# A change to a kernel

A Trainium2 kernel in raw Bass. Each change is traced through the code before it is run; then its result is given, and at the end why.

## The inputs

From the reference program:

~~~python
kernel_name = 'mk_vit_tower_d1_tok_img768_r4_4915f4'
~~~

The reference program's inputs, by name, type and shape:

~~~text
x: float32 [4, 3, 64, 64]
L0_tok_W0: float32 [64, 48]
L0_tok_b0: float32 [64]
L0_tok_W1: float32 [64, 192]
L0_tok_b1: float32 [64]
L0_tok_W2: float32 [64, 768]
L0_tok_b2: float32 [64]
L0_tok_Wf: float32 [192, 192]
L0_tok_bf: float32 [192]
L0_tok_idx0: int32 [4096]
L0_tok_idx1: int32 [1024]
L0_tok_idx2: int32 [256]
L0_attn_W_qkv: float32 [2304, 192]
L0_attn_W_out: float32 [192, 768]
L0_ffn_Wr: float32 [192, 8]
L0_ffn_w1: float32 [8, 192, 768]
L0_ffn_w3: float32 [8, 192, 768]
L0_ffn_w2: float32 [8, 768, 192]
L0_ffn_s1: float32 [192, 768]
L0_ffn_s3: float32 [192, 768]
L0_ffn_s2: float32 [768, 192]
~~~

## The kernel

This version passes the check below. Parts that the changes do not touch are left out, as marked.

~~~python
from contextlib import ExitStack
import numpy as np
import concourse.bass as bass
from concourse import mybir
ALU = mybir.AluOpType
ACT = mybir.ActivationFunctionType
AX = mybir.AxisListType
F32 = mybir.dt.float32
F32R = mybir.dt.float32r
I32 = mybir.dt.int32
P = 128
B = 4
CH = 3
GP = 16
EMB = 64
N1, C1 = 1024, 12
N2, C2 = 256, 48
X12 = 8 * B * C1 + 2 * B * C2
TOK = 256
N = B * TOK
NT = N // P
D = 192
KC = 2
TAIL = D - P
DW = P + 2 * TAIL
PLANES = 3
HEADS = 12
DH = 64
INNER = HEADS * DH
PAIRS = HEADS // 2
LOGIT_GAIN = 8.0
EXPERTS = 8
FF = 768
FM = FF // P
CAP = 320
CT = (P, P, CAP - 2 * P)
SLOTS = EXPERTS * CAP
DROPPED = 8192.0
SHARED_CHUNK = 512
RSQRT_START = float(0x5F3759DF)
RW = DW + 2
INIT_ROWS = 5
TRASH = N
LN_EPS = 1e-5
W13 = 2 * FF
def vit_tower(nc, ins, out):
    with ExitStack() as ctx:
        def sem(name):
            return ctx.enter_context(nc.semaphore(name))
        def sb(name, shape, dt=F32, where=ctx):
            return where.enter_context(nc.sbuf_tensor(name, shape, dt))
        slots_in = nc.dram_tensor("slots_in", [SLOTS, RW], F32, kind="Internal").ap()
        bank = ctx.enter_context(nc.psum_tensor("bank", [P, 8, 512], F32))
# ... lines 54 to 83 left out
        tok = ExitStack()
        idx0 = sb("idx0_s", [P, 2 * GP], I32, tok)
        idx12 = sb("idx12_s", [P, N1 + N2], I32, tok)
        patch_no = sb("patch_no", [P, 8 + 2], F32, tok)
# ... lines 88 to 91 left out
        x1p = sb("x1p", [B * C1, N1], F32, tok)
        g0 = sb("g0", [P, 2, GP, B * CH], F32, tok)
        s0 = sb("s0", [P, 2, B, GP * CH], F32, tok)
        s1g = sb("s1g", [P, B, 96], F32, tok)
        s2g = sb("s2g", [P, B, 96], F32, tok)
        w0t = sb("w0t", [GP * CH, EMB], F32, tok)
        w1t = sb("w1t", [96, 2, EMB], F32, tok)
        w2t = sb("w2t", [96, 8, EMB], F32, tok)
# ... lines 100 to 102 left out
        wft = sb("wft", [P, 2, D], F32, tok)
        x0t = sb("x0t", [GP * CH, 2, B, P], F32, tok)
        x1t = sb("x1t", [96, 2, B, 64], F32, tok)
        x2t = sb("x2t", [96, 8, B, 16], F32, tok)
# ... lines 107 to 149 left out
        idx12_in, x12_in = sem("idx12_in"), sem("x12_in")
        g0_in = [sem("g0_in_half0"), sem("g0_in_half1")]
        raw_in = [sem("raw_in_0"), sem("raw_in_1")]
        w2e_in = [sem("w2e_in_0"), sem("w2e_in_1")]
# ... lines 154 to 168 left out
        tok_copied = sem("tok_copied")
        fused = sem("fused")
        h_in = sem("h_in")
        wq_split = sem("wq_split")
        early_zeroed = sem("early_zeroed")
        xn_ready = sem("xn_ready")
# ... lines 175 to 179 left out
        k_ready = sem("k_ready")
        vproj_done = sem("vproj_done")
        v_ready = sem("v_ready")
        scores_done = sem("scores_done")
        max_ready = sem("max_ready")
        exp_done = sem("exp_done")
        norm_done = sem("norm_done")
        pt_done = sem("pt_done")
        pt_ready = sem("pt_ready")
        pv_done = sem("pv_done")
        o_ready = sem("o_ready")
        oproj_done = sem("oproj_done")
        resid_done = sem("resid_done")
        pool_hi = sem("pool_hi")
        pool_lo = sem("pool_lo")
        reg_waited = sem("reg_waited")
        raw_split = sem("raw_split")
        xn2_ready = sem("xn2_ready")
        xs1_ready = sem("xs1_ready")
        x2t_done = sem("x2t_done")
        x2_hi_ready = sem("x2_hi_ready")
        x2_lo_ready = sem("x2_lo_ready")
        wr_split = sem("wr_split")
        logits_done = sem("logits_done")
        lsh_ready = sem("lsh_ready")
        ex_ready = sem("ex_ready")
        topk_ready = sem("topk_ready")
        late_zeroed = sem("late_zeroed")
        sct_done = sem("sct_done")
        sct_copied = sem("sct_copied")
        sc_lo_ready = sem("sc_lo_ready")
        rank_rows = sem("rank_rows")
        rank_read = sem("rank_read")
        slot_ready = sem("slot_ready")
        gu_done = sem("gu_done")
        gate_ready = sem("gate_ready")
        hid_ready = sem("hid_ready")
        xdt_done = sem("xdt_done")
        xd_hi_ready = sem("xd_hi_ready")
        xd_lo_ready = sem("xd_lo_ready")
        ye_done = sem("ye_done")
        ye_copied = sem("ye_copied")
        ys_done = sem("ys_done")
        ys_read = sem("ys_read")
        onehot = we[:].rearrange("p a c n -> p (a c n)")
        STEPS = ["t2", "o2", "i2_0", "i2_1", "t1", "o1", "t0_0", "a_0", "t0_1", "a_1"]
        STEP = {s: i + 1 for i, s in enumerate(STEPS)}
        NPRE = 6
        X2_BANK = (6, 7, 6, 1)
        MSTEPS = [(c, m) for c in range(N // SHARED_CHUNK) for m in range(FM)]
        GROUPS = [(k, g) for k in range(2) for g in range(NT // 4)]
        block = ctx.enter_context(nc.Block())
        @block.sync
        def _(sp):
            sp.dma_start(idx0[:], ins["idx0"]).then_inc(idx_in, 16)
            sp.dma_start(idx12[:], ins["idx12"].broadcast_to((P, N1 + N2))).then_inc(idx12_in, 16)
            sp.dma_start(patch_no[:], ins["patch_no"]).then_inc(idx12_in, 16)
            sp.dma_start(x12[:], ins["x12"]).then_inc(x12_in, 16)
            raw_qkv = raw[:].rearrange("p a c -> p (a c)")[:, 0:KC * 3 * INNER]
            for dst, src in ((ident, "ident"), (w2t, "w2t"), (w1t, "w1t"), (w0t, "w0t"), (i1m, "i1m"), (i2m, "i2m"),
                             (bcat, "bcat"), (wft, "wft"), (tri, "tri"), (iota8, "iota8"), (token_no, "token_no"),
                             (trash_no, "trash_no")):
                sp.dma_start(dst[:], ins[src]).then_inc(consts_in, 16)
            sp.dma_start(wr_raw[:], ins["wr"]).then_inc(wr_in, 16)
            sp.dma_start(raw_qkv, ins["wqkv"]).then_inc(wqkv_in, 16)
            sp.dma_start(wo[:], ins["wo"]).then_inc(wo_in, 16)
            sp.dma_start(w2s[:], ins["w2"][EXPERTS]).then_inc(w2s_in, 16)
            for e in range(2):
                sp.dma_start(w2e[:, e], ins["w2"][e]).then_inc(w2e_in[e], 16)
            sp.wait_ge(empty_ready, 2)
            rows = slots_in.rearrange("(q p r) d -> q p (r d)", p=P, r=INIT_ROWS)
            for q in range(SLOTS // (P * INIT_ROWS)):
                sp.dma_start(rows[q], empty[:].rearrange("p r d -> p (r d)")).then_inc(slots_empty, 16)
            sp.dma_start(out[TRASH:TRASH + CAP].rearrange("(p r) d -> p r d", r=INIT_ROWS),
                         empty[0:CAP // INIT_ROWS, :, 0:D]).then_inc(out_base, 16)
            sp.wait_ge(wq_split, 2)
            sp.dma_start(raw[:, 0], ins["w13"][EXPERTS]).then_inc(raw_in[0], 16)
            sp.dma_start(raw[:, 1], ins["w13"][0]).then_inc(raw_in[1], 16)
            sp.wait_ge(raw_split, 1)
            sp.dma_start(raw[:, 0], ins["w13"][1]).then_inc(raw_in[0], 16)
            sp.wait_ge(scattered, 16 * 2 * NT)
            def load_slots(e, par):
                full = slots_in[bass.ds(e * CAP, 2 * P), :].rearrange("(t p) d -> p t d", p=P)
                sp.dma_start(xd[:, par, 0:2, :], full).then_inc(xd_in[par], 16)
                sp.dma_start(xd[0:CT[2], par, 2, :], slots_in[bass.ds(e * CAP + 2 * P, CT[2]), :]).then_inc(xd_in[par], 16)
            def load_up(e, par):
                sp.wait_ge(raw_split, e + 2)
                sp.dma_start(raw[:, 1 - par], ins["w13"][bass.ds(e + 2, 1)].rearrange("o p c -> (o p) c")).then_inc(raw_in[1 - par], 16)
            def load_down(e, par):
                sp.wait_ge(ye_done, 3 * e + 3)
                sp.dma_start(w2e[:, par], ins["w2"][bass.ds(e + 2, 1)].rearrange("o p m d -> (o p) m d")).then_inc(w2e_in[par], 16)
            load_slots(0, 0)
            load_slots(1, 1)
            for t in range(NT):
                sp.wait_ge(ys_read, t + 1)
                sp.dma_start(out[t * P:(t + 1) * P], h[:, t]).then_inc(out_base, 16)
            load_up(0, 0)
            sp.wait_ge(xd_lo_ready, 1)
            load_slots(2, 0)
            load_up(1, 1)
            load_down(0, 0)
            sp.wait_ge(xd_lo_ready, 2)
            load_slots(3, 1)
            with sp.Fori(1, EXPERTS // 2 - 1) as ee:
                for par in range(2):
                    e = 2 * ee + par
                    load_up(e, par)
                    load_down(e - 1, 1 - par)
                    sp.wait_ge(xd_lo_ready, e + 1)
                    load_slots(e + 2, par)
            load_down(EXPERTS - 3, 1)
        @block.gpsimd
        def _(pool):
            nc.gpsimd.memset(empty[:], 0.0).then_inc(empty_ready, 1)
            pool.wait_ge(idx_in, 16)
            for half in range(2):
                for g in range(GP):
                    c = half * GP + g
                    nc.gpsimd.indirect_dma_start(out=g0[:, half, g, :], out_offset=None, in_=ins["x0"],
                                                 in_offset=bass.IndirectOffsetOnAxis(ap=idx0[:, c:c + 1], axis=0)).then_inc(g0_in[half], 16)
            def split(n, dst):
                src = raw[:, n % 2]
                pool.wait_ge(raw_in[n % 2], 16 * (n // 2 + 1))
                nc.gpsimd.tensor_scalar(dst[:, 0:2].rearrange("p c n -> p (c n)"), src, 1.0, 0.0, ALU.mult, ALU.add).then_inc(pool_hi, 1)
                pool.wait_ge(pool_hi, n + 1)
                nc.gpsimd.tensor_tensor(dst[:, 2], src[:, 0:W13], dst[:, 0].bitcast(F32), ALU.subtract).then_inc(pool_lo, 1)
                pool.wait_ge(pool_lo, n + 1)
                nc.gpsimd.tensor_tensor(dst[TAIL:P, 1], src[TAIL:P, W13:2 * W13], dst[TAIL:P, 1].bitcast(F32), ALU.subtract).then_inc(raw_split, 1)
                pool.wait_ge(raw_split, n + 1)
            pool.wait_ge(g0_in[0], 16 * GP)
            pool.wait_ge(g0_in[1], 16 * GP)
            split(0, ws[:])
            pool.wait_ge(picked, 3)
# ... lines 313 to 327 left out
            def add_rows(e, par, before=None):
                if before is not None:
                    pool.wait_ge(added[1 - par], before)
                for s, rows in enumerate(CT):
                    pool.wait_ge(ye_copied, 3 * e + s + 1)
                    pool.sem_inc(reg_waited, 1)
                    nc.gpsimd.indirect_dma_start(out=out, out_offset=bass.IndirectOffsetOnAxis(ap=wn[0:rows, par, s, 1:2].bitcast(I32), axis=0),
                                                 in_=ye[0:rows, par, s, :], in_offset=None,
                                                 compute_op=ALU.add).then_inc(added[par], 16)
            def next_hi(e, par, landed):
                pool.wait_ge(raw_in[1 - par], 16 * landed)
                pool.wait_ge(gu_done, len(MSTEPS) + FM * e + FM)
                pool.sem_inc(reg_waited, 1)
                nc.gpsimd.tensor_scalar(we[:, par, 0:2].rearrange("p c n -> p (c n)"), raw[:, 1 - par], 1.0, 0.0, ALU.mult, ALU.add).then_inc(pool_hi, 1)
# ... lines 342 to 355 left out
        def _(pe):
            mm = nc.tensor.matmul
            def product(dst, w, x_hi, x_lo):
                mm(dst, w[:, 2], x_hi[:, 0], start=True, stop=False)
                mm(dst, w[:, 0], x_lo[:, 0], start=False, stop=False)
                mm(dst, w[:, 1], x_lo[:, 1], start=False, stop=False)
                mm(dst, w[:, 1], x_hi[:, 1], start=False, stop=False)
                return mm(dst, w[:, 0], x_hi[:, 0], start=False, stop=True)
            def product_by_token(dst, x_hi, x_lo, w):
                mm(dst, x_hi[:, 0], w[:, 2], start=True, stop=False)
                mm(dst, x_lo[:, 0], w[:, 0], start=False, stop=False)
                mm(dst, x_lo[:, 1], w[:, 1], start=False, stop=False)
                mm(dst, x_hi[:, 1], w[:, 1], start=False, stop=False)
                return mm(dst, x_hi[:, 0], w[:, 0], start=False, stop=True)
            pe.wait_ge(x12_split, 2)
            pe.wait_ge(picks, 1)
            for q in range(2):
                for i, part in enumerate((x12_lo, x12_hi)):
                    for k in range(2):
                        at = 8 * B * C1 + (k * B + 2 * q) * C2
                        t = mm(bank[0:2 * C2, 6, q * N2:(q + 1) * N2], part[:, at:at + 2 * C2], onehot[:, 8 * N1 + k * N2:8 * N1 + (k + 1) * N2],
                               start=(i == 0 and k == 0), stop=(i == 1 and k == 1))
            t.then_inc(picked, 1)
# ... lines 379 to 385 left out
            pe.wait_ge(grouped, 1)
            for b in range(B):
                t = nc.tensor.transpose(bank[0:96, 0, b * P:(b + 1) * P], s2g[:, b], ident[:])
            t.then_inc(pe_tok, 1)
            pe.wait_ge(tok_copied, STEP["t2"])
            for g in range(8):
                t = mm(bank[0:EMB, 2, 0:EMB], x2t[:, g].rearrange("p b t -> p (b t)"), w2t[:, g], start=(g == 0), stop=(g == 7))
            t.then_inc(pe_tok, 1)
            pe.wait_ge(tok_copied, STEP["o2"])
            for half in range(2):
                mm(bank[0:EMB, 6 + half, :], o2s[:], i2m[:, half], start=True, stop=True).then_inc(pe_tok, 1)
            pe.wait_ge(picks, 2)
            for half in range(2):
                for i, part in enumerate((x12_lo, x12_hi)):
                    for k in range(8):
                        t = mm(bank[0:B * C1, 4 + half, :], part[:, k * B * C1:(k + 1) * B * C1],
                               onehot[:, k * N1 + half * 512:k * N1 + (half + 1) * 512], start=(i == 0 and k == 0), stop=(i == 1 and k == 7))
                t.then_inc(picked, 1)
            for half in range(2):
                pe.wait_ge(picked_copied, 2 + half)
                for j in range(4 * half, 4 * half + 4):
                    t = nc.tensor.transpose(bank[:, 0, j * B * C1:(j + 1) * B * C1], x1p[:, j * P:(j + 1) * P], ident[0:B * C1, 0:B * C1])
            t.then_inc(turned, 1)
            pe.wait_ge(grouped, 2)
            for b in range(B):
                t = nc.tensor.transpose(bank[0:96, 1, b * P:(b + 1) * P], s1g[:, b], ident[:])
            t.then_inc(pe_tok, 1)
            pe.wait_ge(tok_copied, STEP["t1"])
            for q in range(2):
                for c in range(2):
                    t = mm(bank[:, 3, q * EMB:(q + 1) * EMB], x1t[:, c, 2 * q:2 * q + 2].rearrange("p b t -> p (b t)"), w1t[:, c],
                           start=(c == 0), stop=(c == 1))
            t.then_inc(pe_tok, 1)
            pe.wait_ge(tok_copied, STEP["o1"])
            for half in range(2):
                for q in range(2):
                    mm(bank[EMB:P, 4 + half, q * TOK:(q + 1) * TOK], o1s[:, q], i1m[:, half], start=True, stop=True)
            def turn_half(half):
                pe.wait_ge(grouped_0, half + 1)
                for b in range(B):
                    t = nc.tensor.transpose(bank[0:GP * CH, half, b * P:(b + 1) * P], s0[:, half, b], ident[:])
                t.then_inc(pe_tok, 1)
            def level_0(half):
                pe.wait_ge(tok_copied, STEP[f"t0_{half}"])
                mm(bank[0:EMB, 4 + half, :], w0t[:], x0t[:, half].rearrange("p b t -> p (b t)"),
                   start=True, stop=True).then_inc(pe_tok, 1)
            def fuse(half, b, done):
                dst = bank[:, (2, 6)[half] + b // 2, b % 2 * D:(b % 2 + 1) * D]
                mm(dst, cat_a[:, half, b], wft[:, 0], start=True, stop=False)
                t = mm(dst, cat_b[:, half, b], wft[0:EMB + 1, 1], start=False, stop=True)
                if done:
                    t.then_inc(fused, 1)
            turn_half(0)
            level_0(0)
            pe.wait_ge(tok_copied, STEP["a_0"])
            fuse(0, 0, False)
            fuse(0, 1, True)
            turn_half(1)
            fuse(0, 2, False)
            fuse(0, 3, True)
            level_0(1)
            pe.wait_ge(tok_copied, STEP["a_1"])
            fuse(1, 0, False)
            fuse(1, 1, True)
            fuse(1, 2, False)
            fuse(1, 3, True)
            def turn_x(b):
                pe.wait_ge(xn_ready, b + 1)
                for c in range(KC):
                    for half in range(2):
                        t = nc.tensor.transpose(bank[:, 6, c * TOK + half * P:c * TOK + (half + 1) * P],
                                                xn[:, half, c * P:(c + 1) * P], ident[:])
                t.then_inc(xt_done, 1)
            def project(col):
                product(bank[:, 4, 0:TOK], wq[:, :, col:col + P], xt_hi, xt_lo).then_inc(proj_done, 1)
            def project_q(b, p, first=False):
                if not first:
                    pe.wait_ge(k_ready, PAIRS * b + p)
                if p == 0:
                    pe.wait_ge(xt_lo_ready, b + 1)
                project(p * P)
            def project_k(b, p):
                pe.wait_ge(q_ready, PAIRS * b + p + 1)
                project(INNER + p * P)
            def project_v(side, sh, bk):
                cols = slice(2 * INNER + side * (INNER // 2), 2 * INNER + (side + 1) * (INNER // 2))
                rows = slice(sh * P, (sh + 1) * P)
                product_by_token(bank[:, bk, 0:INNER // 2], xt_hi[:, :, rows], xt_lo[:, :, rows], wq[:, :, cols]).then_inc(vproj_done, 1)
            def scores(b, hd):
                u = HEADS * b + hd
                if hd % 2 == 0:
                    pe.wait_ge(q_ready, PAIRS * b + hd // 2 + 1)
                    pe.wait_ge(k_ready, PAIRS * b + hd // 2 + 1)
                if hd >= 2:
                    pe.wait_ge(exp_done, u - 1)
                for half in range(2):
                    t = mm(bank[:, hd % 2, half * TOK:(half + 1) * TOK], qt[:, hd // 2 % 2, half * P:(half + 1) * P],
                           kz[:, hd // 2 % 2, hd % 2], start=True, stop=True)
                t.then_inc(scores_done, 1)
            def turn_probs(b, hd):
                u = HEADS * b + hd
                pe.wait_ge(norm_done, u + 1)
                if hd >= 2:
                    pe.wait_ge(pt_ready, u - 1)
                for sh in range(2):
                    for half in range(2):
                        t = nc.tensor.transpose(bank[:, 2 + hd % 2, sh * TOK + half * P:sh * TOK + (half + 1) * P],
                                                prob[:, hd % 2, half, sh * P:(sh + 1) * P], ident[:])
                t.then_inc(pt_done, 1)
            def values(b, hd):
                u = HEADS * b + hd
                pe.wait_ge(pt_ready, u + 1)
                if hd == 0:
                    pe.wait_ge(v_ready, 4 * b + 2)
                if hd == HEADS // 2:
                    pe.wait_ge(v_ready, 4 * b + 4)
                if hd % 2 == 0 and hd:
                    pe.wait_ge(o_ready, PAIRS * b + hd // 2)
                rows = slice(hd % 2 * DH, (hd % 2 + 1) * DH)
                for sh in range(2):
                    t = mm(bank[rows, 5, 0:TOK], v[:, sh, hd * DH:(hd + 1) * DH], prob_t[:, hd % 2, sh],
                           start=(sh == 0), stop=(sh == 1))
                t.then_inc(pv_done, 1)
            def project_out(b, half, bk):
                pe.wait_ge(o_ready, PAIRS * b + PAIRS)
                for p in range(PAIRS):
                    t = mm(bank[:, bk, 0:D], ot[:, p, half * P:(half + 1) * P], wo[:, p], start=(p == 0), stop=(p == PAIRS - 1))
                t.then_inc(oproj_done, 1)
            turn_x(0)
            pe.wait_ge(wq_split, 2)
            pe.wait_ge(early_zeroed, 1)
            project_q(0, 0, first=True)
            project_v(0, 0, 7)
            project_k(0, 0)
            pe.wait_ge(xt_lo_ready, 1)
            project_v(0, 1, 6)
            project_q(0, 1)
            pe.wait_ge(wo_in, 16)
            project_k(0, 1)
            scores(0, 0)
            def image(b, last):
                for hd in range(HEADS):
                    if hd < HEADS - 1:
                        scores(b, hd + 1)
                    elif not last:
                        scores(b + 1, 0)
                    if hd < HEADS - 4:
                        (project_k if hd % 2 else project_q)(b, hd // 2 + 2)
                    elif not last:
                        (project_k if hd % 2 else project_q)(b + 1, hd // 2 - 4)
                    elif hd > HEADS - 4:
                        turn_x2(hd - (HEADS - 3))
                    if hd == 3:
                        project_v(1, 1, 7)
                    if hd == 7 and not last:
                        pe.wait_ge(v_ready, 4 * b + 4)
                        turn_x(b + 1)
                    turn_probs(b, hd)
                    if hd == 1:
                        pe.wait_ge(v_ready, 4 * b + 2)
                        project_v(1, 0, 6)
                    if hd > 0:
                        values(b, hd - 1)
                    if hd == 9 and not last:
                        project_v(0, 0, 7)
                    if hd == 10 and not last:
                        project_v(0, 1, 6)
                values(b, HEADS - 1)
                if not last:
                    pe.wait_ge(v_ready, 4 * b + 6)
                else:
                    pe.wait_ge(x2_lo_ready, 3)
                project_out(b, 0, 7)
                project_out(b, 1, 6)
            def turn_x2(q):
                pe.wait_ge(xn2_ready, 2 * q + 2)
                if q == 0:
                    pe.wait_ge(v_ready, 4 * B)
                if q == 2:
                    pe.wait_ge(x2_lo_ready, 1)
                for c in range(KC):
                    for i in range(2):
                        t = nc.tensor.transpose(bank[:, X2_BANK[q], c * TOK + i * P:c * TOK + (i + 1) * P],
                                                xs[:, 0, 2 * q + i, c * P:(c + 1) * P], ident[:])
                t.then_inc(x2t_done, 1)
            with pe.Fori(0, B - 1) as b:
                image(b, False)
            image(B - 1, True)
            def logits(tiles):
                for t in tiles:
                    rows = slice(t * P, (t + 1) * P)
                    x = product_by_token(bank[:, 0, t * EXPERTS:(t + 1) * EXPERTS], x2_hi[:, :, rows], x2_lo[:, :, rows], wr)
                return x
            def hidden(n, weights, m, x_hi, x_lo, cols, w):
                pair = 4 + 2 * (m % 2)
                if not (isinstance(n, int) and n < 2):
                    pe.wait_ge(hid_ready, n - 1)
                for half in range(2):
                    at = half * FF + m * P
                    t = product(bank[:, pair + half, 0:w], weights[:, :, at:at + P], x_hi[:, :, cols], x_lo[:, :, cols])
                t.then_inc(gu_done, 1)
            def shared_hidden(n):
                c, m = MSTEPS[n]
                hidden(n, ws, m, x2_hi, x2_lo, slice(c * SHARED_CHUNK, (c + 1) * SHARED_CHUNK), SHARED_CHUNK)
# ... lines 590 to 613 left out
            for i in range(2 * NT):
# ... lines 615 to 620 left out
                for half in range(2):
                    dst = bank[:, b0 + half, :]
                    cols = slice(half * 512, (half + 1) * 512)
                    mm(dst, oh_t[:, k, t * P:(t + 1) * P], sc_lo[:, cols], start=True, stop=False)
                    x = mm(dst, oh_t[:, k, t * P:(t + 1) * P], sc_hi[:, cols], start=False, stop=True)
                x.then_inc(rank_rows, 1)
                if i % 2 == 1 and n < len(MSTEPS):
# ... lines 628 to 641 left out
            def turn_slots(e, par, first=False):
                if first:
                    pe.wait_ge(ys_read, NT)
                else:
                    pe.wait_ge(xd_lo_ready, e)
                pe.wait_ge(xd_in[par], 32 * (e // 2 + 1) if isinstance(e, int) else 32 * (e_pair[0] + 1))
                for c in range(KC):
                    for s, rows in enumerate(CT):
                        t = nc.tensor.transpose(bank[:, c, s * P:s * P + rows], xd[0:rows, par, s, c * P:(c + 1) * P],
                                                ident[0:rows, 0:rows])
                t.then_inc(xdt_done, 1)
            e_pair = [0]
            def expert(e, par, last):
# ... lines 655 to 664 left out
                for s, rows in enumerate(CT):
# ... lines 666 to 670 left out
                    t.then_inc(ye_done, 1)
            turn_slots(0, 0, first=True)
            e_pair_now = [0]
            expert(0, 0, False)
            expert(1, 1, False)
            with pe.Fori(1, EXPERTS // 2 - 1) as ee:
                e_pair[0] = ee
                e_pair_now[0] = ee
                expert(2 * ee, 0, False)
                expert(2 * ee + 1, 1, False)
            e_pair[0] = e_pair_now[0] = EXPERTS // 2 - 1
            expert(EXPERTS - 2, 0, False)
            expert(EXPERTS - 1, 1, True)
        @block.scalar
        def _(sc):
            fn = nc.scalar.activation
            def copied(step, *ops):
                sc.wait_ge(pe_tok, STEP[step])
                for x in ops:
                    last = x()
                last.then_inc(tok_copied, 1)
            def grouped_rows(dst, src, g):
                return fn(dst.rearrange("p b (g c) -> p g b c", g=g), src.rearrange("p (g b c) -> p g b c", g=g, b=dst.shape[1]), ACT.Copy)
            sc.wait_ge(picked, 1)
            fn(x2p[:].rearrange("p q n -> p (q n)"), bank[0:2 * C2, 6, :], ACT.Copy).then_inc(picked_copied, 1)
            sc.wait_ge(turned, 1)
            for q in range(2):
                x = grouped_rows(s2g[:, 2 * q:2 * q + 2], bank[:, 7, q * 4 * C2:(q + 1) * 4 * C2], 2)
            x.then_inc(grouped, 1)
            copied("t2", lambda: fn(x2t[:].rearrange("p g b t -> p b g t"), bank[0:96, 0, :].rearrange("p (b g t) -> p b g t", b=B, g=8), ACT.Copy))
            copied("o2", lambda: fn(o2s[:], bank[0:EMB, 2, 0:EMB], ACT.Copy))
            sc.wait_ge(consts_in, 16 * 12)
            for half in range(2):
                copied(f"i2_{half}", lambda: fn(cat_b[0:EMB, half].rearrange("p b t -> p (b t)"), bank[0:EMB, 6 + half, :],
                                                ACT.Identity, bias=bcat[0:EMB, 1:2]))
            for half in range(2):
                sc.wait_ge(picked, 2 + half)
                fn(x1p[:, half * 512:(half + 1) * 512], bank[0:B * C1, 4 + half, :], ACT.Copy).then_inc(picked_copied, 1)
            sc.wait_ge(turned, 2)
            grouped_rows(s1g[:], bank[:, 0, 0:8 * B * C1], 8).then_inc(grouped, 1)
            copied("t1", lambda: fn(x1t[:].rearrange("p c b t -> p b c t"), bank[0:96, 1, :].rearrange("p (b c t) -> p b c t", b=B, c=2), ACT.Copy))
            copied("o1", lambda: fn(o1s[:].rearrange("p q e -> p (q e)"), bank[:, 3, 0:2 * EMB], ACT.Copy))
            def copy_half(half):
                copied(f"t0_{half}", lambda: fn(x0t[:, half].rearrange("p b t -> p (b t)"), bank[0:GP * CH, half, :], ACT.Copy))
            def copy_level_0(half):
                copied(f"a_{half}", lambda: fn(cat_a[:, half].rearrange("p b t -> p (b t)"), bank[:, 4 + half, :],
                                               ACT.Identity, bias=bcat[:, 0:1]))
            def copy_h(half, q):
                sc.wait_ge(fused, 2 * half + q + 1)
                fn(h[:].rearrange("p (b i) d -> p i b d", i=2)[:, half, 2 * q:2 * q + 2],
                   bank[:, (2, 6)[half] + q, 0:2 * D].rearrange("p (b d) -> p b d", b=2), ACT.Copy).then_inc(h_in, 1)
            copy_half(0)
            copy_level_0(0)
            copy_h(0, 0)
            copy_half(1)
            copy_h(0, 1)
            copy_level_0(1)
            copy_h(1, 0)
            copy_h(1, 1)
            def copy_x(b):
                sc.wait_ge(xt_done, b + 1)
                fn(xt_hi[:].rearrange("p c t -> p (c t)"), bank[:, 6, :], ACT.Copy).then_inc(xt_hi_ready, 1)
            def copy_q(b, p):
                sc.wait_ge(proj_done, HEADS * b + 2 * p + 1)
                fn(qt[:, p % 2], bank[:, 4, 0:TOK], ACT.Copy, scale=LOGIT_GAIN).then_inc(q_ready, 1)
            def copy_v(n, side, sh, bk):
                sc.wait_ge(vproj_done, n)
                fn(v[:, sh, side * (INNER // 2):(side + 1) * (INNER // 2)], bank[:, bk, 0:INNER // 2], ACT.Copy).then_inc(v_ready, 1)
            def exps(b, hd):
                sc.wait_ge(max_ready, HEADS * b + hd + 1)
                for half in range(2):
                    last = fn(prob[:, hd % 2, half], bank[:, hd % 2, half * TOK:(half + 1) * TOK], ACT.Exp,
                              bias=negmax[:, hd % 2, half:half + 1], accum_out=rowsum[:, hd % 2, half:half + 1])
                last.then_inc(exp_done, 1)
            def copy_probs(b, hd):
                u = HEADS * b + hd
                sc.wait_ge(pt_done, u + 1)
                if hd >= 2:
                    sc.wait_ge(pv_done, u - 1)
                fn(prob_t[:, hd % 2].rearrange("p s t -> p (s t)"), bank[:, 2 + hd % 2, :], ACT.Copy).then_inc(pt_ready, 1)
            def copy_o(b, p):
                sc.wait_ge(pv_done, HEADS * b + 2 * p + 2)
                fn(ot[:, p], bank[:, 5, 0:TOK], ACT.Copy).then_inc(o_ready, 1)
            copy_x(0)
            copy_q(0, 0)
            copy_v(1, 0, 0, 7)
            copy_v(2, 0, 1, 6)
            copy_q(0, 1)
            exps(0, 0)
            def image(b, last):
                for hd in range(HEADS):
                    if hd < HEADS - 1:
                        exps(b, hd + 1)
                    elif not last:
                        exps(b + 1, 0)
                    if hd in (0, 2, 4, 6):
                        copy_q(b, hd // 2 + 2)
                    if hd in (8, 10) and not last:
                        copy_q(b + 1, hd // 2 - 4)
                    if hd > HEADS - 4 and last:
                        copy_x2(hd - (HEADS - 3))
                    if hd == 3:
                        copy_v(4 * b + 4, 1, 1, 7)
                    if hd == 7 and not last:
                        sc.wait_ge(proj_done, HEADS * (b + 1))
                        copy_x(b + 1)
# ... lines 777 to 787 left out
            def copy_x2(q):
                sc.wait_ge(x2t_done, q + 1)
                fn(x2_hi[:, :, q * TOK:(q + 1) * TOK], bank[:, X2_BANK[q], :].rearrange("p (c t) -> p c t", c=KC), ACT.Copy).then_inc(x2_hi_ready, 1)
            with sc.Fori(0, B - 1) as b:
                image(b, False)
            image(B - 1, True)
            def silu(n, m, w):
                sc.wait_ge(gu_done, n + 1)
                if not (isinstance(n, int) and n < 2):
                    sc.wait_ge(hid_ready, n - 1)
                fn(gate[:, m % 2, 0:w], bank[:, 4 + 2 * (m % 2), 0:w], ACT.Silu).then_inc(gate_ready, 1)
            for n in range(NPRE):
                silu(n, MSTEPS[n][1], SHARED_CHUNK)
                if n == 1:
                    copy_x2(3)
                    sc.wait_ge(xn2_ready, NT)
                    fn(xs[:, 1, :, 0:DW], xs[:, 0, :, 0:DW], ACT.Copy).then_inc(xs1_ready, 1)
                if n == 2:
                    sc.wait_ge(lsh_ready, 1)
                    fn(big[1][:], big[0][:], ACT.Exp).then_inc(ex_ready, 1)
            sc.wait_ge(late_zeroed, 3)
            sc.wait_ge(sct_done, 1)
            fn(sc_hi[0:EXPERTS], bank[0:EXPERTS, 0:2, :].rearrange("p a c -> p (a c)"), ACT.Copy).then_inc(sct_copied, 1)
            sc.wait_ge(sct_done, 2)
            fn(oh_t[0:EXPERTS, 0], bank[0:EXPERTS, 2:4, :].rearrange("p a c -> p (a c)"), ACT.Copy).then_inc(sct_copied, 1)
            sc.wait_ge(sct_done, 3)
            fn(oh_t[0:EXPERTS, 1], bank[0:EXPERTS, 0:2, :].rearrange("p a c -> p (a c)"), ACT.Copy).then_inc(sct_copied, 1)
            for n in range(NPRE, len(MSTEPS)):
                silu(n, MSTEPS[n][1], SHARED_CHUNK)
            def split_slots(e):
                sc.wait_ge(xdt_done, e + 1)
                fn(xd_hi[:], bank[:, 0:KC, 0:CAP], ACT.Copy).then_inc(xd_hi_ready, 1)
            def copy_out(e, par, stored=None):
                if stored is not None:
                    sc.wait_ge(added[par], stored)
                for s, rows in enumerate(CT):
                    sc.wait_ge(ye_done, 3 * e + s + 1)
                    fn(ye[0:rows, par, s], bank[0:rows, 2 + (3 * par + s) % 2, 0:D], ACT.Copy,
                       scale=wn[0:rows, par, s, 0:1]).then_inc(ye_copied, 1)
            def expert(e, par, last, stored=None):
                for m in range(FM):
                    silu(len(MSTEPS) + FM * e + m, m, CAP)
                if not last:
                    split_slots(e + 1)
                copy_out(e, par, stored)
# ... lines 833 to 838 left out
            expert(EXPERTS - 2, 0, False, 48 * (EXPERTS // 2 - 1))
            expert(EXPERTS - 1, 1, True, 48 * (EXPERTS // 2 - 1))
        @block.vector
        def _(vec):
# ... lines 843 to 845 left out
            def step(x):
                x.then_inc(dve, 1)
                steps[0] += 1
                vec.wait_ge(dve, offset[0] + steps[0])
# ... lines 850 to 862 left out
            def split_lo(src, dst, cols, signal):
                tt(dst[:, 2, cols], src[:, 0, cols], dst[:, 0, cols].bitcast(F32), ALU.subtract)
                tt(dst[TAIL:P, 1, cols], src[TAIL:P, 1, cols], dst[TAIL:P, 1, cols].bitcast(F32), ALU.subtract).then_inc(signal, 1)
# ... lines 866 to 877 left out
            def regroup(half):
                vec.wait_ge(g0_in[half], 16 * GP)
                nc.vector.tensor_copy(s0[:, half].rearrange("p b (g c) -> p b g c", g=GP),
                                      g0[:, half].rearrange("p g (b c) -> p b g c", b=B)).then_inc(grouped_0, 1)
            def inv_std_steps(m, a, n):
                cols = slice(a, a + n)
                var, y, t, half_v = ve[:, cols], rstd[:, cols], nt1[:, cols], hv[:, cols]
                yield ts(var, m[:, cols, 1], LN_EPS, None, ALU.add)
                yield ts(y.bitcast(I32), var.bitcast(I32), 1, None, ALU.arith_shift_right)
                yield ts(y.bitcast(I32), y.bitcast(I32), -1.0, RSQRT_START, ALU.mult, ALU.add)
                yield ts(half_v, var, -0.5, None, ALU.mult)
                for _ in range(3):
                    yield tt(t, y, y, ALU.mult)
                    yield tt(t, t, half_v, ALU.mult)
                    yield stt(y, t, 1.5, y, ALU.add, ALU.mult)
            def inv_std(m, a, n):
                for x in inv_std_steps(m, a, n):
                    step(x)
            def half_moments(half, images):
                for b in images:
                    c = half * B + b
                    step(nc.vector.bn_stats(stats[:, c], h[:, 2 * b + half]))
                    step(nc.vector.bn_aggr(mv[:, c], stats[:, c]))
            regroup(0)
            regroup(1)
            for q in range(2):
                vec.wait_ge(h_in, q + 1)
                half_moments(0, (2 * q, 2 * q + 1))
            inv_std(mv, 0, B)
            vec.wait_ge(h_in, 3)
            half_moments(1, (0,))
            inv_std(mv, B, 1)
            def normalize(b):
                for half in range(2):
                    t = 2 * b + half
                    m = mv[:, bass.ds(half * B + b, 1), 0]
                    r = rstd[:, bass.ds(half * B + b, 1)]
                    for to, cols in ((slice(0, D), slice(0, D)), (slice(D, DW), slice(P, D))):
                        x = ts(xn[:, half, to], h[:, bass.ds(t, 1), cols].rearrange("p o d -> p (o d)"), m, r, ALU.subtract, ALU.mult)
                x.then_inc(xn_ready, 1)
            def rest_x(b):
                vec.wait_ge(xt_hi_ready, b + 1)
                tt(xt_lo[:].rearrange("p c t -> p (c t)"), bank[:, 6, :], xt_hi[:].rearrange("p c t -> p (c t)").bitcast(F32),
                   ALU.subtract).then_inc(xt_lo_ready, 1)
            def copy_k(b, p):
                vec.wait_ge(proj_done, HEADS * b + 2 * p + 2)
                nc.vector.tensor_copy(kz[0:DH, p % 2, 0], bank[0:DH, 4, 0:TOK])
                nc.vector.tensor_copy(kz[DH:P, p % 2, 1], bank[DH:P, 4, 0:TOK]).then_inc(k_ready, 1)
            def head_max(b, hd):
                vec.wait_ge(scores_done, HEADS * b + hd + 1)
                nc.vector.tensor_reduce(negmax[:, hd % 2], bank[:, hd % 2, :].rearrange("p (h s) -> p h s", h=2), AX.X, ALU.max,
                                        negate=True).then_inc(max_ready, 1)
            def head_norm(b, hd):
                vec.wait_ge(exp_done, HEADS * b + hd + 1)
                step(nc.vector.reciprocal(rinv[:, hd % 2], rowsum[:, hd % 2]))
                for half in range(2):
                    x = ts(prob[:, hd % 2, half], prob[:, hd % 2, half], rinv[:, hd % 2, half:half + 1], None, ALU.mult)
                x.then_inc(norm_done, 1)
            normalize(0)
            rest_x(0)
            half_moments(1, (1,))
            copy_k(0, 0)
            vec.wait_ge(h_in, 4)
            half_moments(1, (2, 3))
            inv_std(mv, B + 1, B - 1)
            copy_k(0, 1)
            head_max(0, 0)
            head_norm(0, 0)
            def earlier_moments():
                for t in range(NT - 2):
                    yield nc.vector.bn_aggr(mv2[:, t], stats2[:, t])
                yield from inv_std_steps(mv2, 0, NT - 2)
            def image(b, last):
                moments = earlier_moments()
                for hd in range(HEADS):
                    if hd < HEADS - 1:
                        head_max(b, hd + 1)
                    elif not last:
                        head_max(b + 1, 0)
                    if hd in (1, 3, 5, 7):
                        copy_k(b, hd // 2 + 2)
                    if hd == 9 and not last:
                        copy_k(b + 1, 0)
                    if hd < HEADS - 1:
                        head_norm(b, hd + 1)
                    elif not last:
                        head_norm(b + 1, 0)
                        copy_k(b + 1, 1)
                    if hd == 5 and not last:
                        vec.wait_ge(xt_done, b + 1)
                        normalize(b + 1)
                    if hd == 7 and not last:
                        rest_x(b + 1)
                    if last:
                        for _, x in zip(range(3), moments):
                            step(x)
                    if hd == 8 and last:
                        vec.wait_ge(proj_done, HEADS * B)
                    if HEADS - 4 <= hd < HEADS - 1 and last:
                        for t in range(2):
                            normalize_2(2 * (hd - (HEADS - 4)) + t)
                    if hd > HEADS - 4 and last:
                        rest_x2(hd - (HEADS - 3))
                for half in range(2):
                    vec.wait_ge(oproj_done, 2 * b + half + 1)
                    ht = h[:, bass.ds(2 * b + half, 1)].rearrange("p o d -> p (o d)")
                    st = stats2[:, bass.ds(2 * b + half, 1)].rearrange("p o d -> p (o d)")
                    tt(ht, bank[:, 7 - half, 0:D], ht, ALU.add).then_inc(resid_done, 1)
                    vec.wait_ge(resid_done, 2 * b + half + 1)
                    step(nc.vector.bn_stats(st, ht))
            def normalize_2(t):
                ts(xs[:, 0, t, 0:D], h[:, t], mv2[:, t, 0:1], rstd[:, t:t + 1], ALU.subtract, ALU.mult)
                ts(xs[:, 0, t, D:DW], h[:, t, P:D], mv2[:, t, 0:1], rstd[:, t:t + 1], ALU.subtract, ALU.mult).then_inc(xn2_ready, 1)
            def rest_x2(q):
                vec.wait_ge(x2_hi_ready, q + 1)
                cols = slice(q * TOK, (q + 1) * TOK)
                tt(x2_lo[:, :, cols], bank[:, X2_BANK[q], :].rearrange("p (c t) -> p c t", c=KC), x2_hi[:, :, cols].bitcast(F32),
                   ALU.subtract).then_inc(x2_lo_ready, 1)
# ... lines 996 to 1001 left out
            offset[0] = per_image * (B - 2)
            image(B - 1, True)
            for t in (NT - 2, NT - 1):
                step(nc.vector.bn_aggr(mv2[:, t], stats2[:, t]))
# ... lines 1006 to 1008 left out
            def wide(x):
                return x.unsqueeze(2).to_broadcast([P, NT, EXPERTS])
            def mul_hidden(n, m, dst, w):
                vec.wait_ge(gate_ready, n + 1)
                tt(dst, gate[:, m % 2, 0:w], bank[:, 5 + 2 * (m % 2), 0:w], ALU.mult).then_inc(hid_ready, 1)
            done = [0]
            def shared_mul():
                n = done[0]
                if n < len(MSTEPS):
                    c, m = MSTEPS[n]
                    mul_hidden(n, m, hs[:, m, c * SHARED_CHUNK:(c + 1) * SHARED_CHUNK], SHARED_CHUNK)
                    done[0] += 1
# ... lines 1021 to 1038 left out
            def choose(k, vals, top, idx):
                step(nc.vector.tensor_reduce(top, vals, AX.X, ALU.max))
                step(tt(key, vals, wide(top), ALU.is_lt))
                step(stt(key, key, float(EXPERTS), iota8[:], ALU.mult, ALU.add))
                step(nc.vector.tensor_reduce(idx, key, AX.X, ALU.min))
                step(tt(oh[:, k], iota8[:], wide(idx), ALU.is_equal))
# ... lines 1045 to 1099 left out
            def rest_slots(e, par, added_before=None):
                vec.wait_ge(xd_hi_ready, e + 1)
                if added_before is not None:
                    vec.wait_ge(added[par], added_before)
                nc.vector.tensor_copy(wn[:, par, 0:2], xd[:, par, 0:2, DW:RW])
                nc.vector.tensor_copy(wn[0:CT[2], par, 2], xd[0:CT[2], par, 2, DW:RW])
                tt(xd_lo[:], bank[:, 0:KC, 0:CAP], xd_hi[:].bitcast(F32), ALU.subtract).then_inc(xd_lo_ready, 1)
            def next_lo(e, par, m):
                w = W13 // (FM // 2)
                cols = slice(m // 2 * w, (m // 2 + 1) * w)
                src, dst = raw[:, par].rearrange("p (c n) -> p c n", c=KC), we[:, 1 - par]
                if m == 0:
                    vec.wait_ge(pool_hi, e + 3)
                if m % 2 == 0:
                    tt(dst[:, 2, cols], src[:, 0, cols], dst[:, 0, cols].bitcast(F32), ALU.subtract)
                else:
                    x = tt(dst[TAIL:P, 1, cols], src[TAIL:P, 1, cols], dst[TAIL:P, 1, cols].bitcast(F32), ALU.subtract)
                    if m == FM - 1:
                        x.then_inc(raw_split, 1)
            def expert(e, par, added_before=None, splits=True):
                if not (isinstance(e, int) and e == 0):
                    vec.wait_ge(ye_done, 3 * e)
                for m in range(FM):
                    mul_hidden(len(MSTEPS) + FM * e + m, m, he[:, m], CAP)
                    if splits:
                        next_lo(e, par, m)
                if not (isinstance(e, int) and e == EXPERTS - 1):
                    rest_slots(e + 1, 1 - par, added_before)
# ... lines 1128 to 1135 left out
def _interp(n_in, n_out):
    pos = (np.arange(n_out, dtype=np.float32) + np.float32(0.5)) * np.float32(n_in / n_out) - np.float32(0.5)
    pos = np.clip(pos, 0.0, n_in - 1).astype(np.float32)
    i0 = np.floor(pos).astype(np.int64)
    i1 = np.minimum(i0 + 1, n_in - 1)
    w = (pos - i0).astype(np.float32)
    m = np.zeros((n_in, n_out), np.float32)
    m[i0, np.arange(n_out)] += np.float32(1.0) - w
    m[i1, np.arange(n_out)] += w
    return m
def _layout(x, W0, b0, W1, b1, W2, b2, Wf, bf, idx0, idx1, idx2, Wqkv, Wout, Wr, w1, w3, w2, s1, s3, s2):
    def patches(p):
        n = 64 // p
        return x.reshape(B, CH, n, p, n, p).transpose(2, 4, 0, 3, 5, 1).reshape(n * n, B * p * p * CH)
    a = {"x0": patches(1)}
    a["x12"] = np.concatenate([patches(2).reshape(P, 8 * B * C1), patches(4).reshape(P, 2 * B * C2)], 1)
    a["idx0"] = idx0.reshape(2, P, GP).transpose(1, 0, 2).reshape(P, 2 * GP)
    a["idx12"] = np.concatenate([idx1.reshape(64, 2, 8).transpose(2, 1, 0).reshape(1, N1),
                                 idx2.reshape(16, 8, 2).transpose(2, 1, 0).reshape(1, N2)], 1)
    place = np.arange(P, dtype=np.float32)[:, None]
    a["patch_no"] = np.concatenate([place * 8 + np.arange(8, dtype=np.float32), place * 2 + np.arange(2, dtype=np.float32)], 1)
    a["w0t"] = W0.T
    a["w1t"] = W1.T.reshape(2, 96, EMB).transpose(1, 0, 2)
# ... lines 1159 to 1182 left out
    def chunks(w):
        tail = np.concatenate([w[..., P:, :], w[..., P:, :]], -2)
        return np.stack([w[..., 0:P, :], tail], -2)
# ... lines 1186 to 1193 left out
def kernel(x, L0_tok_W0, L0_tok_b0, L0_tok_W1, L0_tok_b1, L0_tok_W2, L0_tok_b2, L0_tok_Wf, L0_tok_bf,
# ... lines 1195 to 1203 left out
    ins = {k: nc.dram_tensor(f"in_{k}", a.shape, mybir.dt.from_np(a.dtype), kind="ExternalInput").ap() for k, a in arrays.items()}
    out = nc.dram_tensor("out_tokens", (N + CAP, D), F32, kind="ExternalOutput").ap()
# ... lines 1206 to 1209 left out
~~~

## The check

Each version is built for the chip and then run in the instruction-level simulator with its race detector on. The run must end, and the outputs must be finite and agree with the reference within bounds. A version can fail by a data race, a semaphore race, a deadlock, NaN or inf, wrong values, a read of memory that it has not written, or a refusal by the build. The simulator fills memory that was never written with NaN and refuses most reads of bytes that still belong to an earlier tile.

## Change 1, to the kernel above

~~~diff
--- before.py
+++ after.py
@@ -224,6 +224,7 @@
         onehot = we[:].rearrange("p a c n -> p (a c n)")
         STEPS = ["t2", "o2", "i2_0", "i2_1", "t1", "o1", "t0_0", "a_0", "t0_1", "a_1"]
         STEP = {s: i + 1 for i, s in enumerate(STEPS)}
+        FUSED_AT = (((2, 0), (2, 1), (3, 0), (3, 1)), ((0, 0), (1, 0), (7, 0), (7, 1)))
         NPRE = 6
         X2_BANK = (6, 7, 6, 1)
         MSTEPS = [(c, m) for c in range(N // SHARED_CHUNK) for m in range(FM)]
@@ -243,6 +244,7 @@
             sp.dma_start(wr_raw[:], ins["wr"]).then_inc(wr_in, 16)
             sp.dma_start(raw_qkv, ins["wqkv"]).then_inc(wqkv_in, 16)
             sp.dma_start(wo[:], ins["wo"]).then_inc(wo_in, 16)
+            sp.wait_ge(g0_in[1], 16 * GP)
             sp.dma_start(w2s[:], ins["w2"][EXPERTS]).then_inc(w2s_in, 16)
             for e in range(2):
                 sp.dma_start(w2e[:, e], ins["w2"][e]).then_inc(w2e_in[e], 16)
@@ -430,7 +432,8 @@
                 mm(bank[0:EMB, 4 + half, :], w0t[:], x0t[:, half].rearrange("p b t -> p (b t)"),
                    start=True, stop=True).then_inc(pe_tok, 1)
             def fuse(half, b, done):
-                dst = bank[:, (2, 6)[half] + b // 2, b % 2 * D:(b % 2 + 1) * D]
+                at = FUSED_AT[half][b]
+                dst = bank[:, at[0], at[1] * D:(at[1] + 1) * D]
                 mm(dst, cat_a[:, half, b], wft[:, 0], start=True, stop=False)
                 t = mm(dst, cat_b[:, half, b], wft[0:EMB + 1, 1], start=False, stop=True)
                 if done:
@@ -445,7 +448,7 @@
             fuse(0, 3, True)
             level_0(1)
             pe.wait_ge(tok_copied, STEP["a_1"])
-            fuse(1, 0, False)
+            fuse(1, 0, True)
             fuse(1, 1, True)
             fuse(1, 2, False)
             fuse(1, 3, True)
@@ -515,6 +518,7 @@
             pe.wait_ge(wq_split, 2)
             pe.wait_ge(early_zeroed, 1)
             project_q(0, 0, first=True)
+            pe.wait_ge(h_in, 5)
             project_v(0, 0, 7)
             project_k(0, 0)
             pe.wait_ge(xt_lo_ready, 1)
@@ -715,18 +719,20 @@
             def copy_level_0(half):
                 copied(f"a_{half}", lambda: fn(cat_a[:, half].rearrange("p b t -> p (b t)"), bank[:, 4 + half, :],
                                                ACT.Identity, bias=bcat[:, 0:1]))
-            def copy_h(half, q):
-                sc.wait_ge(fused, 2 * half + q + 1)
-                fn(h[:].rearrange("p (b i) d -> p i b d", i=2)[:, half, 2 * q:2 * q + 2],
-                   bank[:, (2, 6)[half] + q, 0:2 * D].rearrange("p (b d) -> p b d", b=2), ACT.Copy).then_inc(h_in, 1)
+            def copy_h(n, half, b, images):
+                bk, place = FUSED_AT[half][b]
+                sc.wait_ge(fused, n)
+                fn(h[:].rearrange("p (b i) d -> p i b d", i=2)[:, half, b:b + images],
+                   bank[:, bk, place * D:(place + images) * D].rearrange("p (b d) -> p b d", b=images), ACT.Copy).then_inc(h_in, 1)
             copy_half(0)
             copy_level_0(0)
-            copy_h(0, 0)
+            copy_h(1, 0, 0, 2)
             copy_half(1)
-            copy_h(0, 1)
+            copy_h(2, 0, 2, 2)
             copy_level_0(1)
-            copy_h(1, 0)
-            copy_h(1, 1)
+            copy_h(3, 1, 0, 1)
+            copy_h(4, 1, 1, 1)
+            copy_h(5, 1, 2, 2)
             def copy_x(b):
                 sc.wait_ge(xt_done, b + 1)
                 fn(xt_hi[:].rearrange("p c t -> p (c t)"), bank[:, 6, :], ACT.Copy).then_inc(xt_hi_ready, 1)
@@ -935,9 +941,10 @@
                 x.then_inc(norm_done, 1)
             normalize(0)
             rest_x(0)
+            vec.wait_ge(h_in, 4)
             half_moments(1, (1,))
             copy_k(0, 0)
-            vec.wait_ge(h_in, 4)
+            vec.wait_ge(h_in, 5)
             half_moments(1, (2, 3))
             inv_std(mv, B + 1, B - 1)
             copy_k(0, 1)
~~~

### Trace

1. Hunks in order.
- A constant `FUSED_AT` gives (bank, place) for each half and image.
- SP gets `sp.wait_ge(g0_in[1], 16 * GP)` between the `wo` and `w2s` DMAs.
- `fuse` takes its PSUM place from the table: half 0 in banks 2 and 3, half 1 in banks 0, 1, 7, 7.
- `fuse(1, 0, ...)` now increments `fused`.
- PE gets `pe.wait_ge(h_in, 5)` before `project_v(0, 0, 7)`.
- ScalarE `copy_h` takes a count, half, image and number of images; there are five calls, not four.
- VectorE waits `h_in` 4 before `half_moments(1, (1,))` and 5 before images 2 and 3.

2. Table values. The old expression `(2, 6)[half] + b // 2, b % 2` gave half 0: (2,0),(2,1),(3,0),(3,1). The table's first row is identical. Old half 1 was (6,0),(6,1),(7,0),(7,1); new is (0,0),(1,0),(7,0),(7,1). Columns are `at[1] * D:(at[1] + 1) * D`, at most 384 of the 512 fp32 in a bank. Only images 0 and 1 of half 1 move.

3. SP wait. Could the gathers need something SP issues later? Pool does `memset(empty)`, `wait_ge(idx_in, 16)`, then 32 indirect DMAs. `idx0` is the first DMA SP issues, ahead of the new wait. Half 1 has 16 gathers at 16 each, so 256 = 16 * GP, the whole total. The same value is already awaited by Pool and by `regroup(1)`. No gather waits for `w2s`, `w2e` or the fills of `slots_in`, so there is no cycle. Two DMAs sharing a semaphore can mislead a partial count, but this is the full count, so no other subset of increments meets it. The delayed DMAs keep their semaphores `w2s_in` and `w2e_in`, and starting later cannot expose an earlier writer. Closed by the position of the `idx0` DMA.

4. `fused` counts on PE. `fuse(0,1,True)` makes 1, `fuse(0,3,True)` 2, `fuse(1,0,True)` 3, `fuse(1,1,True)` 4, `fuse(1,3,True)` 5. ScalarE waits 1, 2, 3, 4, 5 in `copy_h(1,0,0,2)`, `(2,0,2,2)`, `(3,1,0,1)`, `(4,1,1,1)`, `(5,1,2,2)`. Each reads exactly what its count covers: bank 2 0:384, bank 3 0:384, bank 0 0:192, bank 1 0:192, bank 7 0:384. All increments come from PE, whose matmuls complete in program order per the Trainium skill's TensorE page. The counts match.

5. Is bank 0 free at `fuse(1, 0)`? Earlier users in this part: `turn_half(0)` writes it, `copy_half(0)` reads it and raises `tok_copied` to STEP["t0_0"] = 7. PE has waited for `tok_copied` STEP["a_1"] = 10. All printed increments of that semaphore come from ScalarE in list order, so 10 implies the read is done. The older reads, `t2` and `grouped_rows(s1g...)`, precede it on ScalarE. The bank is free.

6. Bank 1 at `fuse(1, 1)`: `turn_half(1)` writes it, `copy_half(1)` raises step 9, below 10. Bank 7 at `fuse(1, 2)`: the level 2 product was read at step `i2_1` = 4. Both reads lie behind the wait for 10.

7. Can PE write a bank while ScalarE reads it? With `fused` = 3, ScalarE may read bank 0 while PE writes bank 1. With 4, it reads bank 1 while PE writes bank 7. With 5, it reads bank 7 while PE runs `turn_x(0)` into bank 6. This explains the split of images 0 and 1 over two banks: had both shared bank 0, incrementing after image 0 would have set the read of image 0 against the write of image 1. Here the banks differ at every overlap. During half 0, the `fused` = 1 copy reads bank 2 while PE writes banks 1 and 3, as before.

8. Accumulation bits. Each `fuse` is a start/stop pair issued back to back. `fuse(1,3)` starts in bank 7 after `fuse(1,2)` ended; its start clears bits, not data, so place 0 keeps its sum. Banks 0 and 1 hold only completed fp32 transposes, and start=True overwrites. No open group is damaged.

9. `turn_x(0)` writes bank 6. Its last reader is now the `i2_0` copy (step 3), since half 1 no longer uses that bank. PE has passed step 10. Nothing is pending there.

10. Next writers of banks 0, 1 and 7. `project_q(0, 0, first=True)` waits `xt_lo_ready` 1 because p == 0. That comes from `rest_x(0)`, which waits `xt_hi_ready` 1, from `copy_x(0)`, placed after all five `copy_h` on ScalarE. The explicit `h_in` 5 then covers bank 7 before `project_v(0, 0, 7)`, and covers bank 0 before `scores(0, 0)` and bank 1 before `scores(0, 1)`. Bank 4 in `project_q` was last read at `a_0` = 8.

11. Could the `h_in` 5 wait on PE hang? Five copies give exactly 5, all requiring only `fused` up to 5, issued earlier on PE. It is in fact already met once `xt_lo_ready` has passed. No cycle.

12. `h_in` on VectorE. First loop: waits 1 and 2, reads h tiles 0, 2 then 4, 6, which copies 1 and 2 write. `h_in` 3 then `half_moments(1, (0,))` reads tile 1, written by `copy_h(3, 1, 0, 1)`. `normalize(0)` reads tiles 0 and 1 with mv 0 and 4 and rstd from `inv_std(mv, 0, B)` and `inv_std(mv, B, 1)`: all present. `h_in` 4 precedes the read of tile 3, `h_in` 5 precedes tiles 5 and 7. Is any stale threshold left at 4 for tiles 5, 7? The diff changes that line to 5. The added wait stands after `rest_x(0)`, whose `xt_hi_ready` already follows all copies, so it cannot block. The number of `step` calls is unchanged, so the `dve` offsets hold.

13. Shapes in `copy_h`. Destination `[:, half, b:b + images]` is [128, images, 192]; source `images * 192` columns rearranged with b=images gives the same, including images = 1. ScalarE reading fp32 PSUM into SBUF is legal. Tiles written: half 1, b 0 -> tile 1; b 1 -> tile 3; b 2:4 -> tiles 5, 7; half 0 -> 0, 2, 4, 6. All eight tiles once.

14. Could an earlier `h_in` 3 expose a buffer reused from `tok`? It formerly followed `fuse(1,1)`; now it follows only `fuse(1,0)`. VectorE then writes stats, mv, rstd and xn while `fuse(1,1)` may still read `cat_a`, `cat_b`, `wft`. Formerly `fuse(1,2)` and `fuse(1,3)` could be running at that same point, reading the same `wft` and neighbouring slices. The only new exposure would be an alias on the image 1 slices alone. Allocation lines are left out, so this rests open but is unsupported by any printed line. Where `early_zeroed` and `wq_split` are raised is also left out; neither is changed by the diff.

15. Weighing. No count, bank or threshold fault appears. The riskiest new access is `fuse(1, 0)` into bank 0 and its read under `fused` 3; it is closed by `pe.wait_ge(tok_copied, STEP["a_1"])` before and by the bank change to 1 after. The small residue is a hidden alias or a hidden wait on `h_in`. The version is expected to pass.

Verdict before the run: it passes the check (chance of passing: 92 in 100).

### Result

The version passed the check.

## Why change 1 passed

A near version failed with a data race:

~~~text
PsumBankConflict: PSUM bank conflict (core 0): PE WRITE(bank) and the earlier Activation READ(bank) both use PSUM bank 6, partitions 0-31, and nothing orders them: the earlier instruction is Activation instruction #20 and engine PE is only synchronized with Activation instructions through #19.
Prior Instruction I-2345 : ACT Activation wait:S[fused]>=4 out=[dt.float32@h_set+576:[[1536, 128], [1, 192]]] in=[dt.float32@bank_set+3072:[[4096, 128], [1, 192]], 0, 1, 0] func=ActivationFunctionType.Copy  update:S[h_in]++1
[cut]
~~~

From that version to this one:

~~~diff
--- before.py
+++ after.py
@@ -225,5 +225,5 @@
         STEPS = ["t2", "o2", "i2_0", "i2_1", "t1", "o1", "t0_0", "a_0", "t0_1", "a_1"]
         STEP = {s: i + 1 for i, s in enumerate(STEPS)}
-        FUSED_AT = (((2, 0), (2, 1), (3, 0), (3, 1)), ((0, 0), (6, 0), (7, 0), (7, 1)))
+        FUSED_AT = (((2, 0), (2, 1), (3, 0), (3, 1)), ((0, 0), (1, 0), (7, 0), (7, 1)))
         NPRE = 6
         X2_BANK = (6, 7, 6, 1)
@@ -519,4 +519,5 @@
             pe.wait_ge(early_zeroed, 1)
             project_q(0, 0, first=True)
+            pe.wait_ge(h_in, 5)
             project_v(0, 0, 7)
             project_k(0, 0)
~~~

The easiest break is `turn_x(0)`, which writes PSUM bank 6 right after the last `fuse`. Its printed wait is `xn_ready` 1. `normalize(0)` raises that after VectorE has waited only for `h_in` 3, so copies 4 and 5 on ScalarE may still be reading. The entry `((0, 0), (1, 0), (7, 0), (7, 1))` keeps them in banks 1 and 7, away from bank 6.

The near version had `(6, 0)` for image 1. The message shows the ScalarE copy waiting `fused` >= 4, reading `bank_set+3072` = 6 * 512 and writing `h_set+576` = 3 * 192, tile 3. PE is synchronized through Activation #19, the read is #20: one copy short, matching `h_in` 3. The line of the PE write is cut, but the printed code leaves only `turn_x(0)`: after `fuse(1, 1)` raises `fused` to 4, it is the first PE code to write bank 6, and the next, `project_v(0, 1, 6)`, comes after the wait for `xt_lo_ready` 1, which follows all the copies.

The added `pe.wait_ge(h_in, 5)` stands after `turn_x(0)`, so it could not order that pair. It concerns bank 7, where `project_q`'s wait for `xt_lo_ready` 1 already follows all five copies through `copy_x(0)`; dropping it alone is not run.

The deciding rule, that two engines must be ordered on one bank and quadrant, comes from the message and the Trainium skill's PSUM page.

On a chip. No chip run of this version is shown, and a pass in the simulator leaves that open.

The trace in hindsight. The forecast was right. Step 9 decided it: half 1 no longer uses bank 6, so the last read of it before `turn_x(0)` is the `i2_0` read (`tok_copied` 3), and PE has passed 10. Step 7 pairs the bank 7 read with `turn_x(0)` in bank 6. Step 15 ranks bank 0 as riskiest, while the near run broke at bank 6; the facts for that bank were already set down. The recounted values hold: `fused` and `h_in` reach 5, the 16 gathers of half 1 raise their semaphore to 256, and the columns end at 384. Step 14 rested on left-out allocation lines; the pass settles, for the simulator only, its doubt about an alias on the image 1 slices.

To carry over. When a copy out of PSUM is split and its first part releases a consumer earlier, find which copies the next writer of each bank has really waited for, and check that the remaining copies read other banks.
